# A change to a kernel

A Trainium2 kernel in raw Bass. Each change is traced through the code before it is run; then its result is given, and at the end why.

## The inputs

From the reference program:

~~~python
kernel_name = 'mk_metaformer_d1_conv_nhwc256_r2_303303'
~~~

The reference program's inputs, by name, type and shape:

~~~text
x: float32 [1, 64, 128, 128]
L0_conv_ln_w: float32 [64, 128, 128]
L0_conv_ln_b: float32 [64, 128, 128]
L0_conv_wq: float32 [128, 64]
L0_conv_wk: float32 [128, 64]
L0_conv_wv: float32 [128, 64]
L0_conv_wb: float32 [4, 64]
L0_conv_wg_w: float32 [128, 64]
L0_conv_wg_b: float32 [128]
L0_conv_wrep_w: float32 [64, 128]
L0_conv_wrep_b: float32 [64]
L0_ffn_Wg: float32 [128, 8]
L0_ffn_bg: float32 [8]
L0_ffn_W1: float32 [8, 128, 512]
L0_ffn_b1: float32 [8, 512]
L0_ffn_W2: float32 [8, 512, 128]
L0_ffn_b2: float32 [8, 128]
~~~

## The kernel

This version passes the check below. Parts that the changes do not touch are left out, as marked.

~~~python
from contextlib import ExitStack
import concourse.bass as bass
from concourse import mybir
P = 128
F32 = mybir.dt.float32
F32R = mybir.dt.float32r
F16 = mybir.dt.float16
I32 = mybir.dt.int32
ALU = mybir.AluOpType
ACT = mybir.ActivationFunctionType
AX_X = mybir.AxisListType.X
RSQRT_SEED = float(0x5F3759DF)
BIG = 3.0e38
class Chain:
    def __init__(self, engine, sem):
        self.engine, self.sem, self.count = engine, sem, 0
# ... lines 17 to 20 left out
def wait(engine, sem, value):
    if isinstance(value, int) and value <= 0:
        return
    engine.wait_ge(sem, value)
def rsqrt(nc, chain, y, v, a, b):
    seed_bits = a.bitcast(I32)
    chain.link(nc.vector.tensor_scalar(seed_bits, v.bitcast(I32), 1, None, ALU.arith_shift_right))
    chain.link(nc.vector.tensor_scalar(y.bitcast(I32), seed_bits, -1.0, RSQRT_SEED, ALU.mult, ALU.add))
    for _ in range(3):
# ... lines 30 to 32 left out
def build(nc, x, ln_w, ln_b, wq, wk, wv, wb, wg_w, wg_b, wrep_w, wrep_b, Wg, bg, W1, b1, W2, b2, out):
    _, C, H, W = x.shape
# ... lines 35 to 37 left out
    HALF = H // 2
    R = 4
    UNITS = H // R
    NQ = R * W
    ROWSTATS = 6
    CH = 4
    CR = HALF // CH
    E, _, HID = W1.shape
    HB = HID // P
    TOKENS = C * H
    TILE = 256
# ... lines 49 to 55 stand in the diff
        def sb(name, shape, dt=F32):
            return ctx.enter_context(nc.sbuf_tensor(name, shape, dt))
        def psum(name, shape=(P, 512), dt=F32):
            return ctx.enter_context(nc.psum_tensor(name, list(shape), dt))
        def sem(name):
            return ctx.enter_context(nc.semaphore(name))
        xt = sb("xt", [P, HALF, W])
        shared = sb("shared", [P, HALF, W])
        lnw_sb, lnb_sb = (shared[:, n * 2 * CR:(n + 1) * 2 * CR, :].rearrange("p (a r) w -> p a r w", a=2) for n in range(2))
        lnb_at = [lnb_sb[:, 0], lnb_sb[:, 1], lnw_sb[:, 0], lnw_sb[:, 1]]
        identity = sb("identity", [P, P])
# ... lines 67 to 76 left out
        xsq = sb("xsq", [P, 2 * CH])
# ... lines 78 to 81 left out
        ebits = sb("ebits", [P, 4], I32)
        ebits2 = sb("ebits2", [P, 4], I32)
# ... lines 84 to 93 left out
        wg_sb = sb("wg_sb", [P, E])
# ... lines 95 to 100 left out
        before = sb("before", [P, P])
        counts = sb("counts", [P, 2 * E])
        tiles_i = sb("tiles_i", [P, E], I32)
        tiles_f = [sb(f"tiles_f{k}", [P, E]) for k in range(3)]
        token_id = sb("token_id", [P, HALF])
        tile_no = sb("tile_no", [1, SLOT_TILES])
        tile_expert = sb("tile_expert", [1, SLOT_TILES])
        tile_cmp = sb("tile_cmp", [1, SLOT_TILES])
        w_at = sb("w_at", [1, TILES], I32)
        b1_at = sb("b1_at", [1, TILES], I32)
        blank = sb("blank", [P, ROW])
        b1_flat = b1_sb[:].rearrange("p e b -> p (e b)")
        b1_sq = sb("b1_sq", [P, E * HB])
        b1_sum = sb("b1_sum", [P, 1])
        bgate_all = sb("bgate_all", [P, E])
        tiles_j = sb("tiles_j", [P, E], I32)
        first_row = sb("first_row", [P, E])
# ... lines 118 to 121 left out
        x1 = sba("x1", [P, HALF, W])
        wraw = sba("wraw", [P, 4, 2, C])
        w4h = sba("w4h", [P, 4, P], F32R)
        w4l = sba("w4l", [P, 2, 4, P], F32R)
        wrep_raw = sba("wrep_raw", [C, HC])
        wrep_ordered = sba("wrep_ordered", [C, HC])
# ... lines 128 to 133 left out
        bias_rows = sba("bias_rows", [2 * NH, HALF * W])
# ... lines 135 to 138 left out
        L = [sba(f"L{p}", [P, NH, R, P]) for p in range(2)]
        dve_square_junk = L[1][:].rearrange("p h i k -> p (h i k)")[:, 0:CR * W // 2]
        square_junk = L[0][:].rearrange("p h i k -> p (h i k)")[:, 0:CR * W // 2]
        lmin = [sba(f"lmin{p}", [P, NH * R]) for p in range(2)]
        ph = [sba(f"ph{p}", [P, NH * P], F16) for p in range(2)]
        pl = [sba(f"pl{p}", [P, NH * P], F16) for p in range(2)]
        vh = [sba(f"vh{p}", [P, R, NH, D + 1], F16) for p in range(2)]
        vl = [sba(f"vl{p}", [P, R, NH, D + 1], F16) for p in range(2)]
        gt = [sba(f"gt{p}", [P, R, HC]) for p in range(2)]
        turn = [sba(f"turn{k}", [P, 1]) for k in range(2)]
        rden = [sba(f"rden{k}", [P, 2, NH]) for k in range(2)]
        on = [sba(f"on{k}", [P, 2, HC]) for k in range(2)]
        og = [sba(f"og{p}", [P, R, HC]) for p in range(2)]
# ... lines 152 to 155 left out
        def sbm(name, shape, dt=F32):
            return ctx.enter_context(nc.sbuf_tensor(name, shape, dt))
        pay = sbm("pay", [P, HALF, ROW])
        w_h = [sbm(f"w{n}_h", [P, E, HB, P], F16) for n in (1, 2)]
# ... lines 160 to 167 stand in the diff
        r_a = sbm("r_a", [P, HALF, E])
        r_b = sbm("r_b", [P, HALF, E])
        oh = [sbm(f"oh{k}", [P, HALF, E]) for k in range(2)]
        picked = sbm("picked", [P, HALF, E])
        top = [sbm(f"top{k}", [P, HALF]) for k in range(2)]
        key = sbm("key", [P, HALF])
        gate_e = sbm("gate_e", [P, HALF])
# ... lines 175 to 190 stand in the diff
        B = psum("B")
        AB = [A, B]
        x_in = [sem(f"x_in{c}") for c in range(CH)]
# ... lines 194 to 196 left out
        const_ready = sem("const_ready")
# ... lines 198 to 251 left out
        blanked = sem("blanked")
        xn_ready = sem("xn_ready")
        staged = sem("staged")
        stage_T = sem("stage_T")
        xnT_ready = sem("xnT_ready")
        lg_full = sem("lg_full")
# ... lines 258 to 260 left out
        gate_exp = sem("gate_exp")
        totals_ready = sem("totals_ready")
        totals_summed = sem("totals_summed")
# ... lines 264 to 282 stand in the diff
        y_added = sem("y_added")
        stored = sem("stored")
        xv = x[0].rearrange("c (f i) j -> f c i j", f=2)
# ... lines 286 to 289 left out
        def chunk(c):
            return slice(c * CR, (c + 1) * CR)
# ... lines 292 to 294 left out
        def attention_steps(step, engine):
            for s in range(FIRST):
                step(s, s % 2)
            with engine.Fori(FIRST // 2, UNITS // 2) as g:
                step(2 * g, 0)
                step(2 * g + 1, 1)
            for s in range(UNITS, LAST):
                step(s, s % 2)
        def unit(s, p, delay, operation, *args):
            u = s - delay
            if not isinstance(u, int) or 0 <= u < UNITS:
                operation(u, (p + delay) % 2, *args)
        def rows(u, p):
            if isinstance(u, int):
                return slice((u // 2) * R, (u // 2) * R + R)
            g0 = (u - p) * (R // 2)
            return bass.ds(g0, R)
        BODY = 8
        LOOPS = (5, 45, 77)
        def tile_steps(engine, step, extra=None):
# ... lines 315 to 337 stand in the diff
        def group_steps(engine, step):
            for s in range(4):
                step(s, s % 2)
            with engine.Fori(2, GROUPS // 2) as g:
                step(2 * g, 0)
                step(2 * g + 1, 1)
            for s in range(GROUPS, GROUPS + 2):
                step(s, s % 2)
        def group(s, p, delay, operation):
            g = s - delay
            if not isinstance(g, int) or 0 <= g < GROUPS:
                operation(g, (p + delay) % 2)
        def row_statistics(first, stop):
            for i in range(first, stop):
                last = nc.vector.bn_stats(rowstat[:, i, :], xt[:, i, :])
            return last
        def row_scales(chain, k, eps):
# ... lines 355 to 361 left out
            chain.link(nc.vector.scalar_tensor_tensor(var[:, k], tmp_b[:, k], 1.0 / W, tmp_a[:, k], ALU.mult, ALU.add))
            chain.link(nc.vector.tensor_scalar(rstd2[:, k], var[:, k], eps, None, ALU.add))
            rsqrt(nc, chain, rstd[:, k], rstd2[:, k], tmp_a[:, k], tmp_b[:, k])
        def power_of_two(chain, scale, square, bits, bits2):
            chain.link(nc.vector.tensor_scalar(bits, square.bitcast(I32), 23, None, ALU.arith_shift_right))
# ... lines 367 to 369 left out
            chain.link(nc.vector.tensor_scalar(scale.bitcast(I32), bits2, 23, None, ALU.arith_shift_left))
        @block.sync
        def _(sp):
            for c in range(CH):
                for f in range(2):
                    sp.dma_start(xt[f * C:(f + 1) * C, chunk(c), :], xv[f, :, chunk(c), :]).then_inc(x_in[c], 16)
                if c == 0:
                    for n, w in enumerate((wq, wk, wv, wg_w)):
                        for f in range(2):
                            sp.dma_start(wraw[:, n, f, :], w).then_inc(w_in, 16)
            for f in range(2):
                sp.dma_start(brep[f * C:(f + 1) * C, :], wrep_b.rearrange("(c o) -> c o", o=1)).then_inc(w_in, 16)
            sp.dma_start(wrep_raw[:], wrep_w).then_inc(w_in, 16)
            sp.dma_start(bgrow[:], wg_b.rearrange("(o c) -> o c", o=1)).then_inc(w_in, 16)
            for n in range(2):
                sp.wait_ge(bias_copied, (n + 1) * HALF // R // 2)
                some = slice(n * HALF // 2, (n + 1) * HALF // 2)
                for f in range(2):
                    for h in range(NH):
                        sp.dma_start(biasN[f * C + some.start:f * C + some.stop, h, :],
                                     bias_rows[f * NH + h:f * NH + h + 1, :].rearrange(
                                         "o (i k) -> o i k", i=HALF)[:, some, :]).then_inc(bias_in, 16)
            sp.wait_ge(x1_ready, CH)
            sp.dma_start(w_raw[0][:].rearrange("p a r w -> p (a r w)").rearrange("p (e h) -> p e h", e=E),
                         W1.rearrange("e d h -> d e h")).then_inc(ffn_in, 16)
            sp.dma_start(w_raw[1][:].rearrange("p a r w -> p (a r w)").rearrange("p (e b d) -> p e b d", e=E, b=HB),
                         W2.rearrange("e (b p) d -> p e b d", p=P)).then_inc(ffn_in, 16)
            for e in range(E):
                sp.dma_start(b1_sb[:, e, :], b1[e].rearrange("(b p) -> p b", p=P),
                             allow_slow_non_contiguous=True).then_inc(small_in, 16)
            sp.dma_start(b2_row[:], b2.rearrange("(o e) d -> o (e d)", o=1)).then_inc(small_in, 16)
            sp.dma_start(wg_sb[:], Wg).then_inc(small_in, 16)
            sp.dma_start(bgate_row[:], bg.rearrange("(o e) -> o e", o=1)).then_inc(small_in, 16)
            sp.wait_ge(const_ready, 1)
            for k in range(2):
                sp.dma_start(routed[k].rearrange("(n p) w -> p n w", p=P),
# ... lines 406 to 437 stand in the diff
                    sp.dma_start(shared[f * C:(f + 1) * C, chunk(c), :], outputs_v[1][f, :, chunk(c), :]).then_inc(y_in[c], 16)
            for c in range(CH):
                sp.wait_ge(y_added, c + 1)
                for f in range(2):
                    sp.dma_start(outv[f, :, chunk(c), :], xt[f * C:(f + 1) * C, chunk(c), :]).then_inc(stored, 16)
            sp.wait_ge(stored, 32 * CH)
        @block.gpsimd
        def _(pool):
            chain = Chain(pool, pool_step)
            chain.link(nc.gpsimd.memset(identity[:], 0.0))
            chain.link(nc.gpsimd.affine_select(out=identity[:], in_=identity[:], compare_op=ALU.not_equal, fill=1.0,
                                               base=0, pattern=[[-1, P]], channel_multiplier=1))
            chain.link(nc.gpsimd.memset(wb_sb[:], 0.0))
            for f in range(2):
                pool.dma_start(wb_sb[f * C:(f + 1) * C, f * NH:(f + 1) * NH], wb.rearrange("h c -> c h"),
                               allow_slow_non_contiguous=True).then_inc(wb_in, 16)
# ... lines 454 to 459 left out
            for e in range(E):
                chain.link(nc.gpsimd.memset(order8[:, e:e + 1], float(E - e)))
            chain.link(nc.gpsimd.memset(before[:], 1.0))
            chain.link(nc.gpsimd.affine_select(out=before[:], in_=before[:], compare_op=ALU.is_gt, fill=0.0, base=0,
                                               pattern=[[1, P]], channel_multiplier=-1))
            for f in range(2):
                chain.link(nc.gpsimd.iota(token_id[f * C:(f + 1) * C, :], [[1, HALF]], base=f * HALF,
                                          channel_multiplier=H, allow_small_or_imprecise_dtypes=True))
# ... lines 468 to 474 stand in the diff
                    nc.gpsimd.tensor_copy(xf[:].rearrange("p (r w) -> p r w", w=W), x1[:, rows(u, 0), :]).then_inc(xf_ready, 1)
            def low_x(u, p):
                hi = slice(p * C, (p + 1) * C)
                lo = slice((1 - p) * C, (2 - p) * C)
                pool.wait_ge(xs_high, u + 1)
                wait(pool, og_ready, 2 * (u - 2))
                nc.gpsimd.tensor_tensor(xs[p][lo], xf[hi], xs[p][hi], ALU.subtract).then_inc(xs_ready, 1)
            def gate(u, p, half):
                pool.wait_ge(norm_done, 2 * u + half + 1)
                if half == 0:
                    wait(pool, ogt_full, u - 1)
                    pool.wait_ge(xs_ready, min(u + 3, UNITS) if isinstance(u, int) else u + 3)
# ... lines 487 to 490 left out
            def step(s, p):
                unit(s, p, 0, copy_x1)
                unit(s, p, 3, gate, 0)
                unit(s, p, 3, gate, 1)
                unit(s, p, 0, low_x)
            pool.wait_ge(x1_ready, CH)
            attention_steps(step, pool)
            pool.wait_ge(blanked, 32)
# ... lines 499 to 512 stand in the diff
            pool.wait_ge(meta_ready, 2)
            due = [LEAD + (HALF - LEAD) * t // (SLOT_TILES - 8) for t in range(SLOT_TILES)]
# ... lines 515 to 525 stand in the diff
                if c >= 2:
                    act.wait_ge(lnw_used, c - 1)
                for f in range(2):
                    act.dma_start(lnw_sb[f * C:(f + 1) * C, c % 2], lwv[f, :, chunk(c), :]).then_inc(lnw_in[c % 2], 16)
                if c < 2:
                    for f in range(2):
                        act.dma_start(lnb_sb[f * C:(f + 1) * C, c % 2], lbv[f, :, chunk(c), :]).then_inc(lnb_in[c % 2], 16)
            chain = Chain(act, act_step)
            act.wait_ge(w_in, 12 * 16)
            nc.scalar.activation(wrep_ordered[:].rearrange("o (h c) -> o h c", h=NH),
                                 wrep_raw[:].rearrange("o (c h) -> o h c", h=NH), ACT.Copy).then_inc(wrep_reordered, 1)
            for n in range(3):
                chain.link(nc.scalar.activation(square_junk[:, 0:C], wraw[:, n, 0, :], ACT.Square,
                                                accum_out=sums[:, n:n + 1]))
            for c in range(2, CH):
                act.wait_ge(lnw_used, c + 1)
                for f in range(2):
                    act.dma_start(lnb_at[c][f * C:(f + 1) * C], lbv[f, :, chunk(c), :]).then_inc(lnb_in[c % 2], 16)
            for c in range(CH):
                act.wait_ge(x1_ready, c + 1)
                for k in range(2 if c < CH // 2 else 0):
                    last = nc.scalar.activation(square_junk.rearrange("p (r w) -> p r w", w=W),
                                                x1[:, c * CR + k * CR // 2:c * CR + (k + 1) * CR // 2, :],
                                                ACT.Square, accum_out=xsq[:, 2 * c + k:2 * c + k + 1])
                    if c == CH // 2 - 1 and k == 1:
# ... lines 551 to 553 left out
                for n in range(c * (CR // R), (c + 1) * (CR // R)):
                    act.wait_ge(bias_done, n + 1)
                    nc.scalar.activation(bias_rows[:, n * NQ:(n + 1) * NQ], S[n % 4][0:2 * NH, :], ACT.Copy).then_inc(bias_copied, 1)
            def high_x(u, p):
                act.wait_ge(xf_ready, (u - p) // 2 + 1)
                wait(act, vg_full, 2 * (u - 1))
                hi = slice(p * C, (p + 1) * C)
                nc.scalar.activation(xs[p][hi], xf[hi], ACT.Copy).then_inc(xs_high, 1)
            def high_qk(u, p, n):
                act.wait_ge(qk_full, 2 * u + n + 1)
                if n == 0:
                    wait(act, s_full, 2 * (u - 1))
                nc.scalar.activation(qk[n][0][p][:], A[:], ACT.Copy).then_inc(qk_high, 1)
            def gate_and_high_v(u, p, half):
                act.wait_ge(vg_full, 2 * u + half + 1)
                wait(act, og_ready, 2 * (u - 2) + half + 1)
                av = A[:].rearrange("p (r s c) -> p r s c", r=2, s=2)
                nc.scalar.activation(gt[p][:, 2 * half:2 * half + 2, :], av[:, :, 1, :], ACT.Tanh, scale=0.5)
                nc.scalar.activation(vh[p][:, 2 * half:2 * half + 2, :, 0:D],
                                     av[:, :, 0, :].rearrange("p r (h d) -> p r h d", d=D), ACT.Copy).then_inc(vg_high, 1)
            def high_p(u, p, i):
                act.wait_ge(pt_full, 4 * u + i + 1)
                wait(act, pv_done, 4 * u + i - 1)
                nc.scalar.activation(ph[i % 2][:], PT[i % 2][:], ACT.Copy).then_inc(ph_ready, 1)
            def exponentials(u, p, h):
                act.wait_ge(logits_ready, 4 * u + h + 1)
                for i in range(R):
                    last = nc.scalar.activation(L[p][:, h, i, :], L[p][:, h, i, :], ACT.Exp, scale=-1.0,
                                                bias=lmin[p][:, h * R + i:h * R + i + 1])
                last.then_inc(exp_done, 1)
            def high_og(u, p):
                act.wait_ge(ogt_full, u + 1)
                wait(act, oproj_done, u)
                nc.scalar.activation(ogT_h[:], B[:], ACT.Copy).then_inc(ogt_high, 1)
            def step(s, p):
                unit(s, p, 2, exponentials, 3)
                unit(s, p, 1, gate_and_high_v, 0)
                unit(s, p, 2, high_p, 0)
                unit(s, p, 0, high_x)
                unit(s, p, 2, high_p, 1)
                unit(s, p, 1, gate_and_high_v, 1)
                unit(s, p, 3, high_og)
                unit(s, p, 1, exponentials, 0)
                unit(s, p, 0, high_qk, 0)
                unit(s, p, 1, exponentials, 1)
                unit(s, p, 0, high_qk, 1)
                unit(s, p, 2, high_p, 2)
                unit(s, p, 2, high_p, 3)
                unit(s, p, 1, exponentials, 2)
            attention_steps(step, act)
# ... lines 604 to 614 stand in the diff
                nc.scalar.activation(lgT[p], S[p][0:E, :], ACT.Copy).then_inc(lgT_ready, 1)
            def step(s, p):
                group(s, p, 0, stage_rows)
                group(s, p, 1, copy_transposed)
                group(s, p, 2, copy_logits)
            group_steps(act, step)
# ... lines 621 to 630 left out
                else:
                    last.then_inc(wsq_ready, 1)
            act.wait_ge(hscale_ready, 1)
# ... lines 634 to 641 stand in the diff
                    nc.scalar.activation(fx_h[p][:], AB[p][:, 0:TILE], ACT.Copy).then_inc(fx_high, 1)
                if first:
                    t, p = s, q
                    e = expert_of(act, b1_at, s, HB)
                    for pair in range(2):
                        act.wait_ge(h_full, 2 * t + pair + 1)
                        for k in range(2):
                            b = 2 * pair + k
                            last = nc.scalar.activation(hf[p][:, b, :], S[2 * p + pair][:, k * TILE:(k + 1) * TILE], ACT.Gelu,
# ... lines 651 to 662 stand in the diff
            tile_steps(act, tile_step)
        @block.vector
        def _(dve):
            chain = Chain(dve, dve_step)
            for c in range(CH):
                loaded = range(c, c + 1) if c < CH - 2 else range(c, CH) if c == CH - 2 else range(0)
# ... lines 669 to 674 left out
                k = chunk(c)
# ... lines 676 to 684 left out
            dve.wait_ge(const_ready, 1)
# ... lines 686 to 693 left out
            dve.wait_ge(lnw_used, CH)
            for c in range(CH):
                k = chunk(c)
# ... lines 697 to 699 left out
            dve.wait_ge(x1_ready, CH)
            for k in range(CH, 2 * CH):
                half = x1[:, k * CR // 2:(k + 1) * CR // 2, :].rearrange("p r w -> p (r w)")
                chain.link(nc.vector.tensor_tensor_reduce(
                    dve_square_junk, half, half, scale=1.0, scalar=0.0, op0=ALU.mult, op1=ALU.add,
# ... lines 705 to 742 left out
            def low_p(u, p, i):
                dve.wait_ge(ph_ready, 4 * u + i + 1)
                nc.vector.tensor_tensor(pl[i % 2][:], PT[i % 2][:], ph[i % 2][:], ALU.subtract).then_inc(pl_ready, 1)
            def logits(u, p, h):
                if h % 2 == 0:
                    dve.wait_ge(s_full, 2 * u + h // 2 + 1)
                    if h == 0:
                        wait(dve, pt_full, 4 * (u - 1))
                    nc.vector.memset(turn[h // 2][:], 0.0)
                for i in range(R):
                    last = nc.vector.tensor_tensor_reduce(
                        out=L[p][:, h, i, :], in0=S[h][:, i * P:(i + 1) * P], in1=biasN[:, h, :],
                        scale=logit_scale[:, 0:1], scalar=BIG, op0=ALU.add, op1=ALU.min,
                        accum_out=lmin[p][:, h * R + i:h * R + i + 1])
                last.then_inc(logits_ready, 1)
            def normalise(u, p, half):
                dve.wait_ge(pv_done, 4 * u + 2 * half + 2)
                ov = B[:, 0:2 * NH * (D + 1)].rearrange("p (r h d) -> p r h d", r=2, h=NH)
                wait(dve, og_ready, 2 * u + half - 1)
                nc.vector.reciprocal(rden[half][:], ov[:, :, :, D]).then_inc(rden_ready, 1)
                dve.wait_ge(rden_ready, 2 * u + half + 1)
                nc.vector.tensor_tensor(on[half][:].rearrange("p r (h d) -> p r h d", d=D), ov[:, :, :, 0:D],
                                        rden[half][:].unsqueeze(3).broadcast_to([P, 2, NH, D]), ALU.mult).then_inc(norm_done, 1)
# ... lines 766 to 773 left out
            def step(s, p):
                unit(s, p, 1, logits, 1)
                unit(s, p, 2, low_p, 0)
                unit(s, p, 2, low_p, 1)
                unit(s, p, 1, low_v, 1)
                unit(s, p, 3, low_og)
                unit(s, p, 1, logits, 2)
                unit(s, p, 0, low_qk, 0)
                unit(s, p, 3, residual)
                unit(s, p, 1, logits, 3)
                unit(s, p, 0, low_qk, 1)
                unit(s, p, 2, normalise, 0)
                unit(s, p, 2, low_p, 2)
                unit(s, p, 2, low_p, 3)
                unit(s, p, 0, logits, 0)
                unit(s, p, 2, normalise, 1)
                unit(s, p, 0, low_v, 0)
# ... lines 791 to 812 left out
            dve.wait_ge(const_ready, 1)
# ... lines 814 to 826 left out
            def route(k):
# ... lines 828 to 834 left out
                assert src is picked
# ... lines 836 to 840 left out
                chain.link(nc.vector.tensor_scalar(tiles_i[:], counts[:, E:2 * E], float(TILE - 1), None, ALU.add))
                chain.link(nc.vector.tensor_scalar(tiles_j[:], tiles_i[:], TILE.bit_length() - 1, None, ALU.arith_shift_right))
# ... lines 843 to 850 left out
                chain.link(nc.vector.scalar_tensor_tensor(first_row2[:], first_row[:], float(TILE), counts[:, 0:E], ALU.mult, ALU.add))
                chain.link(nc.vector.tensor_tensor(r_b[:], r_b[:], first_row2[:].unsqueeze(1).broadcast_to(rows_e), ALU.add))
# ... lines 853 to 856 left out
            def expert_table(k, inclusive):
# ... lines 858 to 861 left out
                mine = slice(k * SLOT_TILES, (k + 1) * SLOT_TILES)
                chain.link(nc.vector.tensor_scalar(w_at[:, mine], tile_expert[:], float(HID), None, ALU.mult))
                nc.vector.tensor_scalar(b1_at[:, mine], tile_expert[:], float(HB), None, ALU.mult).then_inc(table_ready, 1)
                dve.wait_ge(table_ready, k + 1)
            inclusive = route(0)
            dve.wait_ge(gate_exp, 1)
            chain.link(nc.vector.tensor_scalar(key[:], gate_e[:], 1.0, None, ALU.add))
# ... lines 869 to 875 stand in the diff
            chain.link(nc.vector.tensor_copy(gstat[:, 0:2], A[:, 0:2]))
            chain.link(nc.vector.tensor_scalar(gstat[:, 3:4], gstat[:, 0:1], float(4 * W), 1e-12, ALU.mult, ALU.add))
            chain.link(nc.vector.tensor_scalar(gstat[:, 4:6], gstat[:, 0:2], 1e-12, None, ALU.max))
# ... lines 879 to 892 left out
            for n in range(2):
                dve.wait_ge(w_high, n + 1)
                nc.vector.scalar_tensor_tensor(w_l[n][:].rearrange("p e b d -> p (e b d)"),
                                               w_raw[n][:].rearrange("p a r w -> p (a r w)"), hscale[:, n:n + 1],
# ... lines 897 to 914 stand in the diff
                        b = slice(2 * pair, 2 * pair + 2)
                        dve.wait_ge(gelu_done, 2 * t + pair + 1)
                        nc.vector.tensor_scalar(hh[p][:, b, :], hf[p][:, b, :], hscale[:, 2:3], None, ALU.mult).then_inc(hh_ready, 1)
                        dve.wait_ge(hh_ready, 2 * t + pair + 1)
                        nc.vector.scalar_tensor_tensor(hl[p][:, b, :], hf[p][:, b, :], hscale[:, 2:3], hh[p][:, b, :],
                                                       ALU.mult, ALU.subtract).then_inc(hl_ready, 1)
            dve.wait_ge(table_ready, 2)
            def add_first(g, j):
                if j == 0:
                    dve.wait_ge(y0_in, 32 * g + 32)
                k = bass.ds(g * CR + j * R, R)
                nc.vector.scalar_tensor_tensor(xt[:, k, :], shared[:, k, :], y_scale[:, 0:1], xt[:, k, :],
                                               ALU.mult, ALU.add).then_inc(y0_added, 1)
            tile_steps(dve, tile_step, add_first)
            dve.wait_ge(y0_added, HALF // R)
            for c in range(CH):
                dve.wait_ge(y_in[c], 32)
                nc.vector.scalar_tensor_tensor(xt[:, chunk(c), :], shared[:, chunk(c), :], y_scale[:, 0:1], xt[:, chunk(c), :],
                                               ALU.mult, ALU.add).then_inc(y_added, 1)
        @block.tensor
        def _(pe):
            pe.wait_ge(const_ready, 1)
            pe.wait_ge(w_in, 12 * 16)
            for n in range(4):
                last = nc.tensor.transpose(PT[0][:, n * P:(n + 1) * P], wraw[:, n].rearrange("o f c -> o (f c)"), identity[:])
            last.then_inc(w_transposed, 1)
            pe.wait_ge(wrep_reordered, 1)
            nc.tensor.transpose(PT[1][:, 0:C], wrep_ordered[:], identity[0:C, 0:C]).then_inc(wrep_transposed, 1)
# ... lines 943 to 945 left out
            for n in range(HALF // R):
                if n % (CR // R) == 0:
                    pe.wait_ge(x1_ready, n // (CR // R) + 1)
                if n == HALF // R - 3:
                    pe.wait_ge(sums_ready, 1)
                    nc.tensor.matmul(B[:, 0:4], ones[:], sums[:, 0:4], start=True, stop=True).then_inc(squares_summed, 1)
                wait(pe, bias_copied, n - 3)
                nc.tensor.matmul(S[n % 4][0:2 * NH, :], wb_sb[:], x1[:, n * R:(n + 1) * R, :].rearrange("p r w -> p (r w)"),
                                 start=True, stop=True).then_inc(bias_done, 1)
            pe.wait_ge(weights_ready, 1)
            def project_qk(u, p, n):
                if n == 0:
                    wait(pe, vg_low, 2 * u)
# ... lines 959 to 979 left out
            def scores(u, p, pair):
                if pair == 0:
                    pe.wait_ge(qk_low, 2 * u + 2)
                wait(pe, logits_ready, 4 * (u - 1) + 2 * pair + 2)
# ... lines 984 to 991 left out
            def transpose_p(u, p, i):
                if i == 0:
                    pe.wait_ge(exp_done, 4 * u + 4)
                wait(pe, pl_ready, 4 * u + i - 1)
# ... lines 996 to 998 left out
            def values(u, p, i):
# ... lines 1000 to 1002 left out
                if i == 0:
                    wait(pe, res_done, u)
# ... lines 1005 to 1014 left out
            def transpose_og(u, p):
                pe.wait_ge(og_ready, 2 * u + 2)
                for i in range(R):
                    last = nc.tensor.transpose(B[:, i * P:(i + 1) * P], og[p][:, i, :], identity[:])
# ... lines 1019 to 1024 left out
            def step(s, p):
                unit(s, p, 0, project_qk, 0)
                unit(s, p, 2, transpose_p, 2)
                unit(s, p, 3, project_out)
                unit(s, p, 0, project_qk, 1)
                unit(s, p, 2, values, 0)
                unit(s, p, 2, transpose_p, 3)
                unit(s, p, 2, values, 1)
                unit(s, p, 0, scores, 0)
                unit(s, p, 2, values, 2)
                unit(s, p, 0, project_vg, 0)
                unit(s, p, 2, values, 3)
                unit(s, p, 1, transpose_p, 0)
                unit(s, p, 1, transpose_p, 1)
                unit(s, p, 0, project_vg, 1)
                unit(s, p, 2, transpose_og)
                unit(s, p, 0, scores, 1)
            attention_steps(step, pe)
# ... lines 1043 to 1045 left out
            def transpose_rows(g, p):
                pe.wait_ge(staged, g + 1)
                wait(pe, xnT_ready, g - 1)
                for i in range(R):
                    last = nc.tensor.transpose(PT[p][:, i * P:(i + 1) * P], stage[p][:, i, :], identity[:])
                last.then_inc(stage_T, 1)
# ... lines 1052 to 1058 stand in the diff
                    last = nc.tensor.matmul(S[2][:, bass.ds(g * (R * E) + i * E, E)], lgT[p][:, i * P:(i + 1) * P],
                                            identity[0:E, 0:E], start=True, stop=True)
                last.then_inc(lg_T, 1)
            def step(s, p):
                group(s, p, 0, transpose_rows)
                group(s, p, 1, gate_logits)
                group(s, p, 2, transpose_logits)
            group_steps(pe, step)
# ... lines 1067 to 1069 left out
                nc.tensor.matmul(B[:, E:2 * E], ones[:], picked[:, HALF - 1, :], start=True, stop=True).then_inc(totals_summed, 1)
            pe.wait_ge(wsq_ready, 1)
            nc.tensor.matmul(A[:, 0:2], ones[:], wsq[:], start=True, stop=True).then_inc(wsq_summed, 1)
            pe.wait_ge(b1_summing, 1)
# ... lines 1074 to 1087 stand in the diff
                    e_first = expert_of(pe, w_at, s, HID)
                    pe.wait_ge(fx_ready, t + 1)
                    for pair in range(2):
                        for k in range(2):
                            dst = S[2 * p + pair][:, k * TILE:(k + 1) * TILE]
                            block_at = bass.ds(e_first + (2 * pair + k) * P, P)
                            nc.tensor.matmul(dst, w1_h[:, block_at], fx_h[p][:], start=True, stop=False)
                            nc.tensor.matmul(dst, w1_h[:, block_at], fx_l[p][:], start=False, stop=False)
                            last = nc.tensor.matmul(dst, w1_l[:, block_at], fx_h[p][:], start=False, stop=True)
                        last.then_inc(h_full, 1)
                if second:
                    t, p = s - 1, 1 - q
                    if e_second is None:
                        e_second = expert_of(pe, w_at, s - 1, HID)
                    wait(pe, y_ready, t - 1)
                    for k in range(2):
                        nc.tensor.matmul(PT[p][:, 0:2 * P].rearrange("p (k d) -> p k d", k=2), ones_x[:],
                                         b2_flat[0:1, bass.ds(e_second + k * P, P)].unsqueeze(1).broadcast_to([1, 2, P]),
                                         start=k == 0, stop=False, skip_group_check=True)
                    pe.wait_ge(hl_ready, 2 * t + 2)
                    for b in range(HB):
                        block_at = bass.ds(e_second + b * P, P)
                        for h_part, w_part in ((hh, w2_h), (hl, w2_h), (hh, w2_l)):
                            for k in range(2):
                                last = nc.tensor.matmul(PT[p][:, k * P:(k + 1) * P], h_part[p][:, b, k * P:(k + 1) * P],
                                                        w_part[:, block_at], start=False,
                                                        stop=b == HB - 1 and w_part is w2_l, skip_group_check=True)
                    last.then_inc(y_full, 1)
                return e_first
            pe.wait_ge(table_ready, 2)
            pe.wait_ge(w_split, 2)
            tile_steps(pe, tile_step)
# ... lines 1120 to 1122 left out
def kernel(**inputs):
# ... lines 1124 to 1128 left out
    for name in INPUTS:
        a = np.ascontiguousarray(inputs[name])
        arrays[f"in_{name}"] = a
        args.append(nc.dram_tensor(f"in_{name}", a.shape, mybir.dt.from_np(a.dtype), kind="ExternalInput").ap())
# ... lines 1133 to 1136 left out
~~~

## The check

Each version is built for the chip and then run in the instruction-level simulator with its race detector on. The run must end, and the outputs must be finite and agree with the reference within bounds. A version can fail by a data race, a semaphore race, a deadlock, NaN or inf, wrong values, a read of memory that it has not written, or a refusal by the build. The simulator fills memory that was never written with NaN and refuses most reads of bytes that still belong to an earlier tile.

## Change 1, to the kernel above

~~~diff
--- before.py
+++ after.py
@@ -49,7 +49,8 @@
     SLOT_TILES = TOKENS // TILE + E - 1
     TILES = 2 * SLOT_TILES
     ROW = W + 4
-    NOWHERE = 1 << 20
+    IN_BUFS = 8
+    YO_BUFS = 4
     WPIECE = E * HID // UNITS
     assert W == P and H == P and 2 * C == P and HC == P and UNITS % 2 == 0
     with ExitStack() as ctx:
@@ -160,8 +161,11 @@
         w_l = [sbm(f"w{n}_l", [P, E, HB, P], F16) for n in (1, 2)]
         b2_parts = sbm("b2_parts", [1, E, HB, P], F32R)
         ones_x = sbm("ones_x", [1, P], F32R)
-        stage = [sbm(f"stage{p}", [P, R, P]) for p in range(2)]
-        xnT = [sbm(f"xnT{p}", [P, R * P]) for p in range(2)]
+        rows_all = sbm("rows_all", [P, IN_BUFS, 2, ROW])
+        rows_in = [rows_all[:, b] for b in range(IN_BUFS)]
+        rows_flat = rows_all[:].rearrange("p b k w -> p (b k w)")
+        stage = [rows_flat[:, p * R * P:(p + 1) * R * P].rearrange("p (r w) -> p r w", r=R) for p in range(2)]
+        xnT = [rows_flat[:, (2 + p) * R * P:(3 + p) * R * P] for p in range(2)]
         hf = [sbm(f"hf{p}", [P, HB, TILE]) for p in range(2)]
         lgT = [hf[p][0:E].rearrange("p b t -> p (b t)")[:, 0:R * P] for p in range(2)]
         lg = sbm("lg", [P, HALF, E])
@@ -175,16 +179,15 @@
         weight = [sbm(f"weight{k}", [P, HALF]) for k in range(2)]
         posf = sbm("posf", [P, HALF])
         pos = [sbm(f"pos{k}", [P, HALF], I32) for k in range(2)]
-        rows_in = [sbm(f"rows_in{p}", [P, 2, ROW]) for p in range(2)]
         fx_h = [sbm(f"fx_h{p}", [P, TILE], F16) for p in range(2)]
         fx_l = [sbm(f"fx_l{p}", [P, TILE], F16) for p in range(2)]
         hh = [sbm(f"hh{p}", [P, HB, TILE], F16) for p in range(2)]
         hl = [sbm(f"hl{p}", [P, HB, TILE], F16) for p in range(2)]
-        meta = sbm("meta", [P, TILES, 2, 2])
-        yidx = [sbm(f"yidx{p}", [P, 2], I32) for p in range(2)]
-        yo = [sbm(f"yo{p}", [P, 2, P]) for p in range(2)]
+        yo = [sbm(f"yo{b}", [P, 2, P]) for b in range(YO_BUFS)]
+        pay_place = pay[:].bitcast(I32)[:, :, W + 1]
+        row_place = [r.bitcast(I32) for r in rows_in]
         routed = [nc.dram_tensor(f"routed{k}", [SLOT_TILES * TILE, ROW], F32, kind="Internal").ap() for k in range(2)]
-        expert_out = [nc.dram_tensor(f"expert_out{k}", [TOKENS + TILES, W], F32, kind="Internal").ap() for k in range(2)]
+        expert_out = [nc.dram_tensor(f"expert_out{k}", [TOKENS + P, W], F32, kind="Internal").ap() for k in range(2)]
         S = [psum(f"S{h}") for h in range(NH)]
         PT = [psum(f"PT{i}") for i in range(2)]
         A = psum("A")
@@ -264,19 +267,17 @@
         meta_ready = sem("meta_ready")
         scattered = [sem(f"scattered{k}") for k in range(2)]
         table_ready = sem("table_ready")
-        rows_loaded = [sem(f"rows_loaded{p}") for p in range(2)]
+        rows_loaded = [sem(f"rows_loaded{b}") for b in range(IN_BUFS)]
         fxT_full = sem("fxT_full")
         fx_high = sem("fx_high")
         fx_ready = sem("fx_ready")
         h_full = sem("h_full")
         gelu_done = sem("gelu_done")
-        meta_kept = sem("meta_kept")
         hh_ready = sem("hh_ready")
         hl_ready = sem("hl_ready")
         y_full = sem("y_full")
         y_ready = sem("y_ready")
-        yidx_ready = sem("yidx_ready")
-        y_sent = [sem(f"y_sent{p}") for p in range(2)]
+        y_sent = [sem(f"y_sent{b}") for b in range(YO_BUFS)]
         y0_in = sem("y0_in")
         y0_added = sem("y0_added")
         y_in = [sem(f"y_in{c}") for c in range(CH)]
@@ -315,23 +316,25 @@
             assert LOOPS[2] == TILES - 1 and all((b - a) % BODY == 0 for a, b in zip(LOOPS, LOOPS[1:]))
             e = None
             for s in range(-1, LOOPS[0]):
-                e = step(s, s % 2, e)
+                e = step(s, s % BODY, e)
             for n in range(2):
                 with engine.Fori(0, (LOOPS[n + 1] - LOOPS[n]) // BODY) as g:
                     e = None
                     for k in range(BODY):
-                        e = step(BODY * g + LOOPS[n] + k, (LOOPS[n] + k) % 2, e)
+                        e = step(BODY * g + LOOPS[n] + k, (LOOPS[n] + k) % BODY, e)
                         if n == 1 and extra and k % 2:
                             extra(g, k // 2)
             e = None
             for s in range(LOOPS[2], TILES + 2):
-                e = step(s, s % 2, e)
+                e = step(s, s % BODY, e)
         def tile_stages(s):
             if not isinstance(s, int):
                 return True, True, True, True
             return s + 1 < TILES, 0 <= s < TILES, 1 <= s <= TILES, s >= 2
         def tile_at(t):
             return slice(t, t + 1) if isinstance(t, int) else bass.ds(t, 1)
+        def sent_count(b, t):
+            return 32 * ((t - b) // YO_BUFS + 1) if t >= b else 0
         def expert_of(engine, table, t, step):
             return engine.value_load(table[0:1, tile_at(t)], min_val=0, max_val=(E - 1) * step)
         GROUPS = HALF // R
@@ -406,32 +409,28 @@
                              blank[:].unsqueeze(1).broadcast_to([P, SLOT_TILES * TILE // P, ROW])).then_inc(blanked, 16)
             routed_v = [r.rearrange("(t k p) w -> t p k w", k=2, p=P) for r in routed]
             outputs_v = [e[0:TOKENS].rearrange("(c f i) w -> f c i w", f=2, i=HALF) for e in expert_out]
-            def load_rows(t, p, slot):
-                wait(sp, meta_kept, t - 1)
-                sp.dma_start(rows_in[p][:], routed_v[slot][t - slot * SLOT_TILES]).then_inc(rows_loaded[p], 16)
-            def load_pairs(first, stop, slot):
-                with sp.Fori(first // 2, stop // 2) as g:
-                    load_rows(2 * g, 0, slot)
-                    load_rows(2 * g + 1, 1, slot)
-            assert SLOT_TILES % 2 == 1
-            LATER = SLOT_TILES + 7
+            def sent_through(t):
+                for b in range(YO_BUFS):
+                    wait(sp, y_sent[b], sent_count(b, t))
+            def load_rows(t):
+                slot, n = divmod(t, SLOT_TILES)
+                wait(sp, y_sent[t % YO_BUFS], sent_count(t % YO_BUFS, t - IN_BUFS))
+                sp.dma_start(rows_in[t % IN_BUFS], routed_v[slot][n]).then_inc(rows_loaded[t % IN_BUFS], 16)
+            LATER = SLOT_TILES + 2 * IN_BUFS
             sp.wait_ge(scattered[0], 16 * HALF)
-            load_rows(0, 0, 0)
-            load_rows(1, 1, 0)
-            load_pairs(2, SLOT_TILES - 1, 0)
-            load_rows(SLOT_TILES - 1, 0, 0)
+            for t in range(SLOT_TILES):
+                load_rows(t)
             sp.wait_ge(scattered[1], 16 * HALF)
-            load_rows(SLOT_TILES, 1, 1)
-            load_pairs(SLOT_TILES + 1, LATER, 1)
-            for p in range(2):
-                sp.wait_ge(y_sent[p], 32 * ((SLOT_TILES + 1 - p) // 2))
+            for t in range(SLOT_TILES, LATER):
+                load_rows(t)
+            sent_through(SLOT_TILES - 1)
             for n in range(2 * CH):
                 c, f = divmod(n, 2)
                 sp.dma_start(shared[f * C:(f + 1) * C, chunk(c), :], outputs_v[0][f, :, chunk(c), :]).then_inc(y0_in, 16)
-                load_rows(LATER + n, n % 2, 1)
-            load_pairs(LATER + 2 * CH, TILES, 1)
-            for p in range(2):
-                sp.wait_ge(y_sent[p], 32 * (TILES // 2))
+                load_rows(LATER + n)
+            for t in range(LATER + 2 * CH, TILES):
+                load_rows(t)
+            sent_through(TILES - 1)
             sp.wait_ge(y0_added, HALF // R)
             for c in range(CH):
                 for f in range(2):
@@ -468,7 +467,8 @@
             chain.link(nc.gpsimd.iota(tile_no[:], [[1, SLOT_TILES]], base=0, channel_multiplier=0,
                                       allow_small_or_imprecise_dtypes=True))
             chain.link(nc.gpsimd.memset(blank[:], 0.0))
-            nc.gpsimd.memset(blank[:, W + 1:W + 2], float(NOWHERE)).then_inc(const_ready, 1)
+            nc.gpsimd.iota(blank[:].bitcast(I32)[:, W + 1:W + 2], [[0, 1]], base=TOKENS,
+                           channel_multiplier=1).then_inc(const_ready, 1)
             def copy_x1(u, p):
                 if p == 0:
                     wait(pool, xs_ready, u)
@@ -499,14 +499,13 @@
             def scatter_rows(k, i):
                 pool.indirect_dma_start(routed[k], bass.IndirectOffsetOnAxis(ap=pos[k][:, i:i + 1], axis=0),
                                         pay[:, i, :], None).then_inc(scattered[k], 16)
-            def send_rows(t, p, slot):
-                pool.wait_ge(yidx_ready, t + 1)
+            def send_rows(t):
                 pool.wait_ge(y_ready, t + 1)
-                last_place = TOKENS - 1 + t
                 for k in range(2):
                     pool.indirect_dma_start(
-                        expert_out[slot], bass.IndirectOffsetOnAxis(ap=yidx[p][:, k:k + 1], axis=0),
-                        yo[p][:, k, :], None, bounds_check=last_place, oob_is_err=False).then_inc(y_sent[p], 16)
+                        expert_out[t // SLOT_TILES],
+                        bass.IndirectOffsetOnAxis(ap=row_place[t % IN_BUFS][:, k, W + 1:W + 2], axis=0),
+                        yo[t % YO_BUFS][:, k, :], None).then_inc(y_sent[t % YO_BUFS], 16)
             pool.wait_ge(meta_ready, 1)
             for i in range(HALF):
                 scatter_rows(0, i)
@@ -515,11 +514,9 @@
             for t in range(SLOT_TILES):
                 for i in range(due[t - 1] if t else 0, min(HALF, due[t])):
                     scatter_rows(1, i)
-                send_rows(t, t % 2, 0)
-            send_rows(SLOT_TILES, 1, 1)
-            with pool.Fori((SLOT_TILES + 1) // 2, SLOT_TILES) as g:
-                send_rows(2 * g, 0, 1)
-                send_rows(2 * g + 1, 1, 1)
+                send_rows(t)
+            for t in range(SLOT_TILES, TILES):
+                send_rows(t)
         @block.scalar
         def _(act):
             for c in range(CH):
@@ -604,11 +601,11 @@
             def stage_rows(g, p):
                 act.wait_ge(xn_ready, g + 1)
                 wait(act, stage_T, g - 1)
-                nc.scalar.activation(stage[p][:], pay[:, bass.ds(g * R, R), 0:W], ACT.Copy).then_inc(staged, 1)
+                nc.scalar.activation(stage[p], pay[:, bass.ds(g * R, R), 0:W], ACT.Copy).then_inc(staged, 1)
             def copy_transposed(g, p):
                 act.wait_ge(stage_T, g + 1)
                 wait(act, lg_full, g - 1)
-                nc.scalar.activation(xnT[p][:], PT[p][:], ACT.Copy).then_inc(xnT_ready, 1)
+                nc.scalar.activation(xnT[p], PT[p][:], ACT.Copy).then_inc(xnT_ready, 1)
             def copy_logits(g, p):
                 act.wait_ge(lg_full, g + 1)
                 wait(act, lg_T, g - 1)
@@ -634,8 +631,9 @@
             for n in range(2):
                 nc.scalar.activation(w_h[n][:].rearrange("p e b d -> p (e b d)"), w_raw[n][:].rearrange("p a r w -> p (a r w)"),
                                      ACT.Copy, scale=hscale[:, n:n + 1]).then_inc(w_high, 1)
-            def tile_step(s, q, _=None):
+            def tile_step(s, m, _=None):
                 tokens, first, second, weighting = tile_stages(s)
+                q = m % 2
                 if tokens:
                     t, p = s + 1, 1 - q
                     act.wait_ge(fxT_full, t + 1)
@@ -651,12 +649,12 @@
                                                         scale=inv_hscale[:, 0:1], bias=b1_flat[:, bass.ds(e + b, 1)])
                         last.then_inc(gelu_done, 1)
                 if weighting:
-                    t, p = s - 2, q
-                    wait(act, y_sent[p], (t // 2) * 32 if isinstance(t, int) else (t - p) * 16)
+                    t, p, b = s - 2, q, (m - 2) % YO_BUFS
+                    wait(act, y_sent[b], sent_count(b, t - YO_BUFS) if isinstance(t, int) else (t - b) * (32 // YO_BUFS))
                     act.wait_ge(y_full, t + 1)
                     for k in range(2):
-                        last = nc.scalar.activation(yo[p][:, k, :], PT[p][:, k * P:(k + 1) * P], ACT.Copy,
-                                                    scale=meta[:, tile_at(t), k, 0:1])
+                        last = nc.scalar.activation(yo[b][:, k, :], PT[p][:, k * P:(k + 1) * P], ACT.Copy,
+                                                    scale=rows_in[(m - 2) % IN_BUFS][:, k, W:W + 1])
                     last.then_inc(y_ready, 1)
             act.wait_ge(table_ready, 2)
             act.wait_ge(small_in, 16 * (E + 3))
@@ -869,7 +867,7 @@
             chain.link(nc.vector.reciprocal(weight[0][:], key[:]))
             chain.link(nc.vector.tensor_tensor(weight[1][:], gate_e[:], weight[0][:], ALU.mult))
             chain.link(nc.vector.tensor_copy(pay[:, :, W], weight[0][:]))
-            nc.vector.tensor_copy(pay[:, :, W + 1], token_id[:]).then_inc(meta_ready, 1)
+            nc.vector.tensor_copy(pay_place, token_id[:]).then_inc(meta_ready, 1)
             expert_table(0, inclusive)
             expert_table(1, route(1))
             dve.wait_ge(wsq_summed, 1)
@@ -897,18 +895,13 @@
                                                w_h[n][:].rearrange("p e b d -> p (e b d)"), ALU.mult, ALU.subtract).then_inc(w_split, 1)
             dve.wait_ge(scattered[0], 16 * HALF)
             nc.vector.tensor_copy(pay[:, :, W], weight[1][:]).then_inc(meta_ready, 1)
-            def tile_step(s, q, _=None):
+            def tile_step(s, m, _=None):
                 tokens, first, second, weighting = tile_stages(s)
+                q = m % 2
                 if tokens:
                     t, p = s + 1, 1 - q
                     dve.wait_ge(fx_high, t + 1)
                     nc.vector.tensor_tensor(fx_l[p][:], AB[p][:, 0:TILE], fx_h[p][:], ALU.subtract).then_inc(fx_ready, 1)
-                    nc.vector.tensor_copy(meta[:, tile_at(t), :, :], rows_in[p][:, :, W:W + 2].unsqueeze(1)).then_inc(meta_kept, 1)
-                if weighting:
-                    t, p = s - 2, q
-                    wait(dve, y_sent[p], (t // 2) * 32 if isinstance(t, int) else (t - p) * 16)
-                    dve.wait_ge(meta_kept, t + 1)
-                    nc.vector.tensor_copy(yidx[p][:].unsqueeze(1), meta[:, tile_at(t), :, 1]).then_inc(yidx_ready, 1)
                 if first:
                     t, p = s, q
                     for pair in range(2):
@@ -1052,7 +1045,7 @@
             def gate_logits(g, p):
                 pe.wait_ge(xnT_ready, g + 1)
                 wait(pe, lgT_ready, g - 1)
-                nc.tensor.matmul(S[p][0:E, :], wg_sb[:], xnT[p][:], start=True, stop=True).then_inc(lg_full, 1)
+                nc.tensor.matmul(S[p][0:E, :], wg_sb[:], xnT[p], start=True, stop=True).then_inc(lg_full, 1)
             def transpose_logits(g, p):
                 pe.wait_ge(lgT_ready, g + 1)
                 for i in range(R):
@@ -1074,14 +1067,15 @@
             nc.tensor.matmul(B[:, 0:1], ones[:], b1_sum[:], start=True, stop=True).then_inc(b1_summed, 1)
             b2_flat = b2_parts[:].rearrange("o e b d -> o (e b d)")
             w1_h, w1_l, w2_h, w2_l = (w[:].rearrange("p e b d -> p (e b d)") for w in (w_h[0], w_l[0], w_h[1], w_l[1]))
-            def tile_step(s, q, e_second=None):
+            def tile_step(s, m, e_second=None):
                 tokens, first, second, weighting = tile_stages(s)
+                q = m % 2
                 e_first = None
                 if tokens:
-                    t, p = s + 1, 1 - q
-                    pe.wait_ge(rows_loaded[p], 16 * (t // 2 + 1) if isinstance(t, int) else (t - p) * 8 + 16)
+                    t, p, b = s + 1, 1 - q, (m + 1) % IN_BUFS
+                    pe.wait_ge(rows_loaded[b], 16 * (t // IN_BUFS + 1) if isinstance(t, int) else (t - b) * (16 // IN_BUFS) + 16)
                     for k in range(2):
-                        last = nc.tensor.transpose(AB[p][:, k * P:(k + 1) * P], rows_in[p][:, k, 0:W], identity[:])
+                        last = nc.tensor.transpose(AB[p][:, k * P:(k + 1) * P], rows_in[b][:, k, 0:W], identity[:])
                     last.then_inc(fxT_full, 1)
                 if first:
                     t, p = s, q
~~~

### Trace

**Step 1. The diff, hunk by hunk.**
- Constants: `NOWHERE` goes; `IN_BUFS = 8` and `YO_BUFS = 4` arrive.
- SBUF: `rows_all` [P, 8, 2, ROW]; `rows_in`, `stage` and `xnT` become views of it.
- Later SBUF: old `rows_in`, `meta` and `yidx` go; `yo` grows to 4; `pay_place` and `row_place` are I32 views; `expert_out` gets TOKENS + P rows.
- Semaphores: 8 `rows_loaded`, 4 `y_sent`; `meta_kept` and `yidx_ready` go.
- `tile_steps`: passes `s % BODY`; `sent_count` is new.
- SP: loads unrolled and gated by `y_sent`; `LATER` changes from `SLOT_TILES + 7` to `SLOT_TILES + 2 * IN_BUFS`.
- Pool: `blank` place column by iota; `send_rows` takes offsets from `row_place`, with no `bounds_check` argument.
- ACT: view operands; `yo[b]` and a scale from `rows_in`.
- DVE: integer place; meta and yidx copies removed.
- PE: `xnT[p]` view; `rows_in[b]` with b modulo 8.

**Step 2. Sizes.** `LOOPS[2] == TILES - 1` gives TILES = 78 and SLOT_TILES = 39, so TOKENS // TILE = 32 and E = 8. P = 128 gives HALF = 64, CR = 16, R = 4, ROW = 132. `rows_all` takes 2112 floats (8448 B) per partition, and the four views use 2048 of them. Added: 8448 + 2048 = 10496 B. Removed: 8192 + 2112 + 1248 + 16 = 11568 B. The SBUF demand of these later tensors falls.

**Step 3. Can a row load overwrite `stage` or `xnT` in use?** `load_rows(0)` follows `sp.wait_ge(scattered[0], 16 * HALF)`. Those scatters follow `meta_ready`, which DVE raises after routing. The routing setup is partly left out, but it consumes logits that PE made from `xnT`. No fault is shown on the printed lines.

**Step 4. Index arithmetic.** At s = -1, m = 7 and q = 1, so t = 0, p = 0, b = 8 % 8 = 0: right. At s = 5, t = 6 and b = 6. The PE wait in a loop is (t - b) * 2 + 16; t = 46, b = 6 gives 96 = 16 * (46 // 8 + 1). For `yo`, t = 46 and b = 2: ACT waits (46 - 2) * 8 = 352 = 32 * 11, the eleven earlier tiles 2, 6, ..., 42. The indices agree.

**Step 5. Can `y_sent` pass early?** The Trainium skill's DMA page warns that two DMAs in flight on one semaphore can fill each other's count. Both DMAs of a tile are counted together, and the next tile of that b is sent only after `y_ready`, which follows ACT's wait for all earlier tiles of that b. The threshold 32 * n therefore means full completion.

**Step 6. Operands.** `row_place[...][:, k, W + 1:W + 2]` is a [P, 1] int32 column. `pay_place` is written from `token_id` before `meta_ready`, and the DMA carries its bits unchanged. The ACT scale is a [P, 1] fp32 column, read after `fxT_full`, which PE raises after `rows_loaded`. PE transposes columns 0:W only, so the integer bits never reach the array.

**Step 7. Blank rows.** Their place is 8192 + p, inside the 8320 rows of `expert_out`, and distinct within one DMA. Do different DMAs write the same row? Yes: each slot holds 9984 - 8192 = 1792 blank rows and only 128 dump rows. The k = 0 and k = 1 DMAs of one tile have no wait between them, so overlapping dump writes are unordered. `outputs_v` reads rows 0:TOKENS only, so values survive, but this remains a possible race report.

**Step 8. SP's sequence.** LATER = 39 + 16 = 55. SP loads tiles 39 to 54, then runs `sent_through(38)`, then issues the first `y0_in` DMA. `load_rows(t)` waits for tile t - 8 to be sent. For t = 54: `y_sent[2]` >= sent_count(2, 46) = 32 * (44 // 4 + 1) = 384, the twelfth tile of b = 2, which is tile 46. No `y0_in` increment exists before tile 46 is sent.

**Step 9. When does DVE need `y0_in`?** The n = 1 loop has s = 8g + 45 + k and calls `extra(g, k // 2)` for odd k. At g = 0, k = 1, after step 46, `add_first(0, 0)` runs `dve.wait_ge(y0_in, 32 * g + 32)`, that is 32. Does tile 46 get sent without DVE's step 47?
- DVE through step 46 has made `fx_l` for tile 47 and `hl` for tile 46.
- PE step 47 completes: transpose 48, first matmuls 47, second matmuls 46.
- PE step 48 transposes tile 49. Its first matmuls for tile 48 wait for `fx_ready` >= 49, made in DVE's step 47.
- ACT step 47 weights tile 45. ACT step 48 copies tile 49, then the `first` part waits for `h_full` >= 97, tile 48's matmuls. The weighting of tile 46 stands after that wait.
- Pool therefore sends only through tile 45.

Tile 45 lets SP load tile 53. Tile 54 waits for 46, 46 for ACT past `h_full` 97, that for PE's tile 48, that for DVE's step 47, that for `y0_in`, and that for SP. The cycle is closed.

**Step 10. Is there slack elsewhere?** `y0_in` >= 32 needs n = 0 and n = 1, and `load_rows(55)`, which waits for tile 47, stands between them. That makes it tighter. In the earlier version LATER was 46 and `load_rows` waited on `meta_kept`, raised at step t - 1. Loads 45 and 46 needed only tiles 43 and 44 kept, so 32 was reached before DVE's first `extra`. Moving LATER by nine tiles creates the cycle.

**Step 11. Weighing.** The dump-row overlap of step 7 depends on how colliding scattered writes are judged, and its rows are never read. The cycle of step 9 depends on fixed program order and counts alone, so every schedule meets it. The forecast is a hang near tile 46, with DVE waiting on `y0_in` and SP on `y_sent[2]`.

Verdict before the run: it deadlocks (chance of passing: 4 in 100).

### Result

The version failed with a data race.

~~~text
RaceCondition: Single-core race (core 0)
WRITE(expert_out0) without proper synchronization with prior op WRITE(expert_out0) that updates y_sent2 to 32, but this WRITE only waited on y_sent2 >= 0. Both are SDMA packets (numbered per (queue, engine) ring, over the whole run, in the order their producers registered them): prior is packet #82 on SWDGE queue 0 (qPoolDynamic) engine 8; current is packet #94 on SWDGE queue 0 (qPoolDynamic) engine 8: same ring (engine 8), but no packet from #82 up to (not including) #94 carries DMB or WB, and a bit on the later packet itself orders nothing before it. Remedy: DMB or WB on the earlier packet ( [cut]
Prior Instruction I-748 :  PL DMACopy out=[dt.float32@expert_out0_set:[[128, 8320], [1, 128]]] in=[dt.float32@yo2_set+128:[[256, 128], [1, 128]], dt.int32@rows_all_set+789:[[2112, 128], [1, 1]], R[Pool_last_index_746]] queue=qPoolDynamic mode=Copy oob_is_err=True cce_op=AluOpType.bypass single_packet=False ant_dge_precooked=False  update:S[y_sent2]+=16
Current Instruction I-787 :  PL DMACopy out=[dt.float32@expert_out0_set:[[128, 8320], [1, 128]]] in=[dt.float32@yo1_set+128:[[256, 128], [1, 128]], dt.int32@rows_all_set+1581:[[2112, 128], [1, 1]], R[Pool_last_index_785]] queue=qPoolDynamic mode=Copy oob_is_err=True cce_op=AluOpType.bypass single_packet=False ant_dge_precooked=False  update:S[y_sent1]+=16
~~~

## Trying a fix

Step 7: I-748 (`yo2`, packet #82) and I-787 (`yo1`, packet #94) collide in `expert_out0`'s dump rows; the remedy text is cut. The bound must drop blank rows. Step 9 holds too: `LATER` returns to 46, and SP orders the `y0_in` pairs that `meta_kept` had paced.

~~~diff
--- before.py
+++ after.py
@@ -417,5 +417,5 @@
                 wait(sp, y_sent[t % YO_BUFS], sent_count(t % YO_BUFS, t - IN_BUFS))
                 sp.dma_start(rows_in[t % IN_BUFS], routed_v[slot][n]).then_inc(rows_loaded[t % IN_BUFS], 16)
-            LATER = SLOT_TILES + 2 * IN_BUFS
+            LATER = SLOT_TILES + IN_BUFS - 1
             sp.wait_ge(scattered[0], 16 * HALF)
             for t in range(SLOT_TILES):
@@ -427,4 +427,6 @@
             for n in range(2 * CH):
                 c, f = divmod(n, 2)
+                if f == 0:
+                    wait(sp, y0_in, 16 * n)
                 sp.dma_start(shared[f * C:(f + 1) * C, chunk(c), :], outputs_v[0][f, :, chunk(c), :]).then_inc(y0_in, 16)
                 load_rows(LATER + n)
@@ -468,5 +470,5 @@
                                       allow_small_or_imprecise_dtypes=True))
             chain.link(nc.gpsimd.memset(blank[:], 0.0))
-            nc.gpsimd.iota(blank[:].bitcast(I32)[:, W + 1:W + 2], [[0, 1]], base=TOKENS,
+            nc.gpsimd.iota(blank[:].bitcast(I32)[:, W + 1:W + 2], [[0, 1]], base=TOKENS + P,
                            channel_multiplier=1).then_inc(const_ready, 1)
             def copy_x1(u, p):
@@ -506,5 +508,6 @@
                         expert_out[t // SLOT_TILES],
                         bass.IndirectOffsetOnAxis(ap=row_place[t % IN_BUFS][:, k, W + 1:W + 2], axis=0),
-                        yo[t % YO_BUFS][:, k, :], None).then_inc(y_sent[t % YO_BUFS], 16)
+                        yo[t % YO_BUFS][:, k, :], None, bounds_check=TOKENS - 1 + t,
+                        oob_is_err=False).then_inc(y_sent[t % YO_BUFS], 16)
             pool.wait_ge(meta_ready, 1)
             for i in range(HALF):
~~~

Blank places start at 8320, above the largest bound, 8268, so none is written, while token places stay below every bound. Only load 46, needing tile 38 sent, stands between the first two `y0_in` DMAs, so the cycle of step 9 opens. The new SP waits count DMAs already issued and cannot block. The build accepted this form of bound earlier. The main risk is an ordering fault that only tiles beyond the first few reach; it looks modest. Chance of passing: 85 in 100.

The patched version passed the check.

The pass bears out the race and shows no deadlock in the patched version, which was not run on a chip. The patch cures both: bounded sends drop the blank rows, and `y0_in` reaches 32 without tile 46 sent. It gives up the sends without `bounds_check` and any overlap of the `y0_in` pairs. The `y0_in` waits were not tested alone. "token places stay below every bound": place 8191 equals tile 0's bound, which still admits it.

## Why change 1 failed

The rule is the message's: here the second DMA's write of the same bytes needs a wait or a barrier, and the DMA page of the Trainium skill agrees that one queue does not order two DMAs. Before the change `bounds_check=last_place` with `NOWHERE` dropped the blank rows, so unordered sends shared no place. `outputs_v` reads only `e[0:TOKENS]`, so as to this race only the checker objects.

The trace in hindsight. Step 7 found the shared dump rows but called them "a possible race report", and step 11 ranked them below the hang as uncertain. The overlap was certain. Slot 0 has 1792 blank rows. Either some tile is wholly blank, or at most 8 tail tiles average at least 224 blanks, so one exceeds 128. In either case k = 0 and k = 1 of one tile hit the same place with no wait between them. This takes each expert's rows to be packed from the start of its tiles, and the lines that compute the row positions are partly left out. All slot-0 sends precede tile 46, where step 9 puts the hang, so the race is met first. Step 7 also named only pairs within a tile; the reported pair lies in `yo2` and `yo1`, so it spans two tiles.

The cycle of steps 8 to 10 recounts correctly, but was not run, since the race stopped the version first. The patched version does not have it: with `LATER` at 46, both chunk-0 `y0_in` DMAs need only tiles through 38 sent, before DVE's first wait for 32.

To carry over. When dropped scatter rows are redirected to shared dump rows, check that no two scatters without a wait or a barrier between them share a dump row: this checker reports overlapping unordered writes even where nobody reads them. Place that race in program order before ranking it against a later hang.
